# A change to a kernel

A Trainium2 kernel in raw Bass. Each change is traced through the code before it is run; then its result is given, and at the end why.

## The inputs

From the reference program:

~~~python
kernel_name = 'mk_cond_resid_d2_seqx_r4_52c477'
_drawn_inputs = setup_inputs
def setup_inputs(seed: int=0):
    np.random.seed(seed)
    _w = jnp.asarray
    def _rec_inputs():
        import jax
        import jax.numpy as jnp
        _rk = jax.random.key(seed)
        x = -0.000125 + 0.9999 * jax.random.normal(jax.random.fold_in(_rk, 1), (8, 256, 1024), jnp.float32)
        _lenS = 256 - jax.random.randint(jax.random.fold_in(_rk, 7), (8,), 0, max(1, 256 // 4) + 1, jnp.int32)
        _lenS2 = 256 - jax.random.randint(jax.random.fold_in(_rk, 8), (8,), 0, max(1, 256 // 4) + 1, jnp.int32)
        itok_B_0_7 = jax.random.randint(jax.random.fold_in(_rk, 11), (8,), 0, 8, jnp.int32)
        itok_B_0_15 = jax.random.randint(jax.random.fold_in(_rk, 12), (8,), 0, 16, jnp.int32)
        return (x, itok_B_0_7, itok_B_0_15)
    x, itok_B_0_7, itok_B_0_15 = _rec_inputs()
    def _L0_cond_setup():
        import jax, jax.numpy as jnp
        import numpy as np
        TOP_K = 2
        LANG_BIAS = 5.0
        SCALING = 32.0 / 16.0
        LANGUAGE_PAD_ID = -1
        key = jax.random.key(seed)
        ks = jax.random.split(key, 6)
        B, T, D, O, E, R = (4, 512, 1024, 1024, 8, 16)
        x = jax.random.normal(ks[0], (B, T, D), dtype=jnp.float32)
        language_ids = jax.random.randint(ks[1], (B,), 0, E).astype(jnp.int64)
        W = jax.random.normal(ks[2], (O, D), dtype=jnp.float32) * (1.0 / np.sqrt(D))
        Wr = jax.random.normal(ks[3], (E, D), dtype=jnp.float32) * (1.0 / np.sqrt(D))
        A = jax.random.normal(ks[4], (E, R, D), dtype=jnp.float32) * (1.0 / np.sqrt(D))
        Bm = jax.random.normal(ks[5], (O, R), dtype=jnp.float32) * 0.0
        Bm = jnp.broadcast_to(Bm, (E, O, R)) + jax.random.normal(ks[5], (E, O, R), dtype=jnp.float32) * 0.02
        return {'x': x, 'language_ids': language_ids, 'W': W, 'Wr': Wr, 'A': A, 'B': Bm}
    _L0_cond_all = _L0_cond_setup()
    _L0_cond_in = {k: v for k, v in _L0_cond_all.items() if k in ('W', 'Wr', 'A', 'B')}
    del _L0_cond_all
    def _L1_cond_setup():
        import jax, jax.numpy as jnp
        import numpy as np
        MAX_LORAS = 16
        IN, OUT = (1024, 1024)
        B, S = (8, 512)
        key = jax.random.key(seed)
        k1, k2, k3 = jax.random.split(key, 3)
        x = jax.random.normal(k1, (B, S, IN), dtype=jnp.float32)
        adapter_ids = jax.random.randint(k2, (B,), 0, MAX_LORAS)
        weight = jax.random.normal(k3, (MAX_LORAS, OUT, IN), dtype=jnp.float32) * 0.02
        return {'x': x, 'adapter_ids': adapter_ids, 'weight': weight}
    _L1_cond_all = _L1_cond_setup()
    _L1_cond_in = {k: v for k, v in _L1_cond_all.items() if k in ('weight',)}
    del _L1_cond_all
    return {'x': x, 'itok_B_0_7': itok_B_0_7, 'itok_B_0_15': itok_B_0_15, 'L0_cond_W': _L0_cond_in['W'], 'L0_cond_Wr': _L0_cond_in['Wr'], 'L0_cond_A': _L0_cond_in['A'], 'L0_cond_B': _L0_cond_in['B'], 'L1_cond_weight': _L1_cond_in['weight']}
def setup_inputs(seed=0):
    import zlib
    import numpy as np
    out = dict(_drawn_inputs(seed))
    spreads = {}
    factors = {'L0_cond_Wr': 4.977}
    for name, (base, spread) in spreads.items():
        noise = np.random.default_rng([zlib.crc32(name.encode()), seed]).standard_normal(out[name].shape)
        drawn = base * np.exp(spread * noise) if base else spread * noise
        out[name] = jnp.asarray(drawn.astype(out[name].dtype))
    for name, factor in factors.items():
        out[name] = (out[name] * factor).astype(out[name].dtype)
    return out
~~~

## The kernel

This version passes the check below. Parts that the changes do not touch are left out, as marked.

~~~python
import concourse.bass as bass
from concourse import mybir
from contextlib import ExitStack
def cond_resid_kernel(nc, x, lang_ids, adapter_ids, w0, wr, a, b, w1, out):
    F32 = mybir.dt.float32
    F32R = mybir.dt.float32r
    I32 = mybir.dt.int32
    U32 = mybir.dt.uint32
    ALU = mybir.AluOpType
    ACT = mybir.ActivationFunctionType
    NB, T, D = x.shape
    E, R, _ = a.shape
    NA = w1.shape[0]
    P = 128
    Q = 4
    S = P // Q
    DQ = D // Q
    M = D // P
    HM = M // 2
    HALF = 512
    XT = HALF // P
    TT = T // P
    SPANS = NB * T // (2 * HALF)
    ER = E * R
    FC = ER + E
# ... lines 26 to 29 left out
    assert ER == P and M == 8 and T == 2 * P and SPANS == 2 and HALF == HM * P
# ... lines 31 to 40 left out
        return 16 * (7 * s + AT[i]) + (12 + k + 1 if by_tile(s, i) else HM * (k + 1))
    def x_item(s, h, t):
        return ("x", s, h, t)
    GROUPS = 3
    NW1 = NB * M
    L1_OUTS = NB * 2 * TT
    OUTS = 4
    KEPT = 4
    DRAINED = 2
    RAW = 3
# ... lines 51 to 58 stand in the diff
    SLOT["ah", 0] = SLOT["ah", 1]
# ... lines 60 to 67 stand in the diff
    FILLS, BEFORE = {}, {}
    for s in range(RAW1):
        here = [item for item in [("ah", 1)] + LOADS + [("w1", n) for n in range(NW1)] if SLOT[item] == s]
# ... lines 71 to 79 stand in the diff
    for i in (4, 3):
        PIECES += [("u", i, r) for r in range(HM)] + [("x", 0, i, k) for k in range(HM)]
        PIECES += [("bd",)] if i == 4 else []
# ... lines 83 to 89 stand in the diff
    for s in range(SPANS):
        for i in ORDER:
            if s == 0 and i in (1, 2):
                continue
            for k in range(HM):
                UNITS += [(s, i, k, low) for low in range(2 if i in (1, 2, 6) else 1)]
    UNIT_AT = {u: n for n, u in enumerate(UNITS)}
    x_rows = x.rearrange("n t d -> (n t) d")
    out_rows = out.rearrange("n t d -> (n t) d")
    a_rows = a.rearrange("e r d -> (e r) d")
    w1_rows = w1.rearrange("n o i -> (n o) i")
    b_rows = b.rearrange("e (p j) r -> e p j r", p=P)
    x1_kept = nc.dram_tensor("x1_kept", [NB, P, M, T], F32, kind="Internal").ap()
    ctx = ExitStack()
    with ctx:
        def sb(name, shape, dt=F32):
            return ctx.enter_context(nc.sbuf_tensor(name, shape, dt))
        def sem(name):
            return ctx.enter_context(nc.semaphore(name))
        OP = HM * HALF
        W_SHAPE, X_SHAPE, RING_SHAPE, B_SHAPE = [P, 10 * OP], [P, M, D], [P, RING, HALF], [P, 2, D]
# ... lines 111 to 123 left out
        bd_hi, bd_lo = sb("bd_hi", [ER, HALF], F32R), sb("bd_lo", [ER, HALF], F32R)
        gT_hi, gT_lo = (lora_g[:, low].rearrange("p (h f) -> p h f", h=2) for low in range(2))
        fac = sb("fac", [P, M, ER + S])
# ... lines 127 to 135 left out
        GT = 2 * XT
# ... lines 137 to 145 left out
        banks = ctx.enter_context(nc.psum_tensor("banks", [P, 8, HALF], F32))
# ... lines 147 to 154 left out
        def u_part(i, r, low):
            if low and i in (7, 5, 4, 3):
                return quarter_w(i, r, turned_w)
            return u_whole(i, low)[:, r]
        early_hi = weights[:, op_at("7h"):op_at("7h") + 2 * OP].rearrange("p (m f) -> p m f", m=M)
        early_lo = weights[:, op_at("6h"):op_at("6h") + 2 * OP].rearrange("p (m f) -> p m f", m=M)
# ... lines 161 to 165 left out
        def quarter_x(h, m, of=tokens_f):
            return of[:, h * XT:(h + 1) * XT, m * P:(m + 1) * P]
        def half_x(h, t, last):
            return tokens_f[:, h * XT + t, last * HALF:(last + 1) * HALF]
# ... lines 170 to 172 left out
        def unit(s, i, k, low, of=ring):
            return of[:, UNIT_AT[s, i, k, low] % RING].rearrange("p (t f) -> p t f", t=XT)
        def x_part(s, i, k, low):
            if s == 0 and i in (1, 2):
                return (early_lo if low else early_hi)[:, (HM if i == 2 else 0) + k].rearrange("p (t f) -> p t f", t=XT)
            if low and i in (7, 5, 4, 3):
                return own_place(i, k, tokens)
            return unit(s, i, k, low)
# ... lines 181 to 183 left out
        def sides(p):
            kind = p[0]
            if kind in ("xl", "xr"):
                t, h = p[1], kind == "xr"
                cut, ms = slice(t * P, (t + 1) * P), slice(h * HM, (h + 1) * HM)
                return (half_x(0, t, h).rearrange("p (m f) -> p m f", m=HM), early_hi[:, ms, cut], early_lo[:, ms, cut])
            if kind in ("wl", "wr"):
                i, r = (1, p[1]) if kind == "wl" else (2, p[1])
                return turned_wf[:, r, (i - 1) * HALF:i * HALF], u_whole(i, 0)[:, r], u_whole(i, 1)[:, r]
            if kind == "b":
                return b_whole, bT_hi, bT_lo
            if kind == "bd":
                return bd_sum, bd_hi[:], bd_lo[:]
            if kind == "u":
                _, i, r = p
                return s2_sum(r) if i == 6 else quarter_w(i, r), u_part(i, r, 0), u_part(i, r, 1)
# ... lines 200 to 205 left out
            return src, x_part(s, i, k, 0), x_part(s, i, k, 1)
        def main_bank(s, r):
            return banks[:, (4 * s + r) % 8, :]
# ... lines 209 to 220 left out
        def kept_slot(e):
            if e >= quarter_at(1, "12", 0):
                return lora_b_f[:].rearrange("p a (b f) -> p (a b) f", b=2)[:, e % KEPT]
            return stage[:].rearrange("p a (b f) -> p (a b) f", b=2)[:, e % KEPT]
        wr_raw = sums2[:, 0, 0:2 * P]
        spare = stage[:].rearrange("p s f -> p (s f)")
        h_all = spare[:, 0:GT * FC].rearrange("p (j f) -> p j f", j=GT)
        def scratch(k):
            at = GT * FC + k * GT * E
            return spare[:, at:at + GT * E].rearrange("p (j e) -> p j e", j=GT)
# ... lines 231 to 237 stand in the diff
        pool_lo_done = sem("pool_lo_done")
        wr_loaded = sem("wr_loaded")
        lang_loaded = sem("lang_loaded")
        adapters_loaded = sem("adapters_loaded")
        wr_zeroed = sem("wr_zeroed")
        consts = sem("consts")
        ones_added = sem("ones_added")
        transposed = sem("transposed")
        fac_done = sem("fac_done")
        setup = sem("setup")
# ... lines 248 to 259 left out
        hi_done = sem("hi_done")
        lo_done = sem("lo_done")
        steps = sem("steps")
# ... lines 263 to 291 left out
        def featured_at(s, h, t):
            return GT * s + XT * h + t
        def w1_part(g, low):
# ... lines 295 to 297 left out
            return weights[:, at:at + 2 * OP].rearrange("p (m f) -> p m f", m=M)
# ... lines 299 to 306 left out
        def x1_place(row, low, of=tokens):
            at = (row % 2) * XT + (0 if low else 2)
# ... lines 309 to 329 left out
        def result_parts(o):
            parts = 2 if o == L1_OUTS - 1 else 1
            return [slice(n * HALF // parts, (n + 1) * HALF // parts) for n in range(parts)]
        def l1_bank(o):
            return banks[:, (o + 4) % 8, :]
        def x_raw(t):
            return turned_wf[:, HM + t]
        def fill(engine, slot, rows, signal, parts=range(Q), j=slice(0, DQ)):
            for c in parts:
                engine.dma_start(raw_tile(slot)[c * S:(c + 1) * S, :].rearrange("p (q j) -> p q j", q=Q)[:, :, j],
                                 rows[:, :, c * DQ:(c + 1) * DQ][:, :, j]).then_inc(signal, 16)
        def fill_x(engine, pair, h, parts=range(Q)):
            rows = x_rows[pair * 2 * P:(pair + 1) * 2 * P, :].rearrange("(n s) d -> s n d", s=S)
            for c in parts:
# ... lines 344 to 351 stand in the diff
        def w0_rows(m):
            return w0.rearrange("(q m s) d -> m s q d", m=M, s=S)[m]
        block = ctx.enter_context(nc.Block())
        @block.sync
        def _(sp):
            def load(item):
                slot = SLOT[item]
                if BEFORE[item] == ("b",):
                    sp.wait_ge(b_turned, 1)
                elif BEFORE[item]:
                    sp.wait_ge(transposed, TURN_AT[BEFORE[item]] + 1)
                if item[0] == "b":
                    for e in range(E):
                        sp.dma_start(raw_tile(slot).rearrange("p (j e r) -> p e j r", j=M, e=E)[:, e],
                                     b_rows[e]).then_inc(b_loaded, 16)
                elif item[0] == "x":
                    t0 = item[1] * 2 * HALF + item[2] * HALF + item[3] * P
                    fill(sp, slot, x_rows[t0:t0 + P, :].rearrange("(q s) d -> s q d", s=S), raw_loaded[slot])
                else:
                    fill(sp, slot, w0_rows(item[1]), raw_loaded[slot])
            def load_w1(n):
                item = ("w1", n)
                if BEFORE[item]:
                    sp.wait_ge(transposed, TURN_AT[BEFORE[item]] + 1)
                else:
                    sp.wait_ge(steps, product_end(1, 3))
# ... lines 378 to 392 stand in the diff
            ids = [sp.value_load(adapters[0:1, r:r + 1], min_val=0, max_val=NA - 1) for r in range(NB)]
            for n in range(NW1):
                load_w1(n)
        @block.gpsimd
        def _(pool):
            nc.gpsimd.memset(wr_raw, 0.0).then_inc(wr_zeroed, 1)
            nc.gpsimd.memset(ident[:], 0.0).then_inc(consts, 1)
            nc.gpsimd.iota(iota_i[:], [[1, E]], base=0, channel_multiplier=0).then_inc(consts, 1)
            pool.wait_ge(consts, 1)
            nc.gpsimd.affine_select(out=ident[:], in_=ident[:], compare_op=ALU.not_equal, fill=1.0, base=0,
                                    pattern=[[-1, P]], channel_multiplier=1).then_inc(consts, 1)
            pool.wait_ge(wr_zeroed, 1)
            for c in range(Q):
                pool.dma_start(wr_raw[c * S:c * S + E, :], wr[:, c * DQ:(c + 1) * DQ]).then_inc(wr_loaded, 16)
            pool.wait_ge(consts, 3)
            nc.gpsimd.tensor_copy(iota_f[:], iota_i[:]).then_inc(setup, 1)
            def add_ones(item):
                m = item[1] % M
                spot = raw_tile(SLOT[item]).rearrange("p (q j) -> p q j", q=Q)[:, :, m * S:(m + 1) * S]
                pool.wait_ge(raw_loaded[SLOT[item]], FILLS[item] * (Q * 16))
                nc.gpsimd.tensor_tensor(spot, spot, ident[:].rearrange("p (q j) -> p q j", q=Q), ALU.add)\
                    .then_inc(ones_added, 1)
            def make_t1(t):
                pool.wait_ge(transposed, TURN_AT[x_item(0, 1, t)] + 1)
                pool.wait_ge(featured, featured_at(0, 0, t) + 1)
                if t == 0:
                    pool.wait_ge(lo_done, LOW_AT["wr", 0] + 1)
# ... lines 420 to 423 left out
            def make_s3(r):
                pool.wait_ge(transposed, TURN_AT["w", HM + r] + 1)
                pool.wait_ge(lo_done, LOW_AT["wl", r] + 1)
                if r == 0:
                    pool.wait_ge(t2_done, XT)
                else:
                    pool.wait_ge(s2_done, r)
                a11, a21 = quarter_w(7, r), quarter_w(5, r)
                nc.gpsimd.tensor_tensor(a11, a11, a21, ALU.subtract).then_inc(s3_done, 1)
            def low(p):
                pool.wait_ge(hi_done, PIECE_AT[p] + 1)
                src, high_part, low_part = sides(p)
# ... lines 436 to 449 stand in the diff
                make_s3(r)
            for n in range(NW1):
                add_ones(("w1", n))
        @block.vector
        def _(dve):
            def turn_half(item):
                kind, h = item[0], item[-1]
                ms = slice(h * HM, (h + 1) * HM)
                if kind == "ah":
                    dve.wait_ge(a_loaded[h], Q * 16)
                    nc.vector.transpose(fac[:, :, 0:ER].rearrange("p m (q s) -> p q m s", q=Q)[:, :, ms],
                                        raw_tile(SLOT[item]).rearrange("p (q m j) -> p q m j", q=Q, m=M)[:, :, ms])\
                        .then_inc(transposed, 1)
                    return
                n = item[1]
                if kind == "xh":
# ... lines 466 to 472 stand in the diff
            def turn(item):
                src = raw_tile(SLOT[item])
                if item[0] == "w":
                    if item[1] < HM:
                        dve.wait_ge(w_loaded[item[1]], Q * 16)
                    else:
                        dve.wait_ge(raw_loaded[SLOT[item]], FILLS[item] * (Q * 16))
                    dst = turned_wf[:, item[1]]
                else:
                    dve.wait_ge(raw_loaded[SLOT[item]], FILLS[item] * (Q * 16))
                if item[0] == "x":
                    if item[1] == 1:
                        dve.wait_ge(steps, product_end(0, 3 if item[2] else 4))
                    dst = tokens_f[:, item[2] * XT + item[3]]
# ... lines 487 to 493 stand in the diff
                dve.wait_ge(hi_done, PIECE_AT[p] + 1)
                if p[0] == "u" and p[1] == 4:
                    dve.wait_ge(s1_done, p[2] + 1)
                if p[0] == "u" and p[1] == 7:
                    dve.wait_ge(s2_done, p[2] + 1)
                if p[0] == "x" and p[2] == 3:
                    dve.wait_ge(t3_done, (p[1] + 1) * XT)
                _, high_part, low_part = sides(p)
                nc.vector.tensor_tensor(low_part, sides(p)[0], high_part.bitcast(F32), ALU.subtract).then_inc(lo_done, 1)
            def lows(kind, *which):
                for r in range(HM):
                    low((kind, *which, r))
            def make_t1(s, t):
                dve.wait_ge(transposed, TURN_AT[x_item(s, 1, t)] + 1)
                dve.wait_ge(featured, featured_at(s, 0, t) + 1)
                dve.wait_ge(lo_done, LOW_AT["x", 1, 1, HM - 1] + 1)
                nc.vector.tensor_tensor(half_x(0, t, 0), half_x(1, t, 0), half_x(0, t, 0), ALU.subtract)\
                    .then_inc(t1_done, 1)
            def make_t2(s, k):
# ... lines 513 to 516 left out
                else:
                    dve.wait_ge(t1_done, 2 * XT)
                    dve.wait_ge(steps, k_end(*UNITS[UNIT_AT[1, 6, k, 1] - RING][0:3]))
                    dst, b22, t1 = unit(1, 6, k, 1, ring_f), quarter_x(1, HM + k), quarter_x(0, k)
                nc.vector.tensor_tensor(dst, b22, t1, ALU.subtract).then_inc(t2_done, 1)
            def make_t3(s, t):
                dve.wait_ge(featured, featured_at(s, 1, t) + 1)
                dve.wait_ge(t1_done, s * XT + t + 1)
# ... lines 525 to 544 left out
            def make_s3(r):
                dve.wait_ge(transposed, TURN_AT["w", HM + r] + 1)
                dve.wait_ge(lo_done, LOW_AT["wl", r] + 1)
                a11, a21 = quarter_w(7, r), quarter_w(5, r)
                nc.vector.tensor_tensor(a11, a11, a21, ALU.subtract).then_inc(s3_done, 1)
            def make_s2(r):
                dve.wait_ge(s3_done, r + 1)
                dve.wait_ge(diagonal, HM + r + 1)
                nc.vector.tensor_tensor(s2_sum(r), quarter_w(4, r), quarter_w(7, r), ALU.subtract).then_inc(s2_done, 1)
            def make_gates(s):
# ... lines 555 to 557 left out
                nc.vector.tensor_tensor(
                    logits.rearrange("p (r t) e -> p r t e", t=TT),
                    h_all[:, :, ER:FC].rearrange("p (r t) e -> p r t e", t=TT),
# ... lines 561 to 593 left out
                h = h_all[:, :, 0:ER].rearrange("p j (e r) -> p j e r", e=E)
# ... lines 595 to 599 left out
            def add_p1(s, r):
                dve.wait_ge(steps, product_end(s, 2, r))
# ... lines 602 to 624 left out
            def turn_w1(n):
# ... lines 626 to 628 left out
                    dve.wait_ge(w1_ready, TURN_BEFORE[n] + 1)
                else:
                    dve.wait_ge(steps, product_end(1, 6 if TURN_SLOT[n] < 2 else 3))
                nc.vector.transpose(w1_turn(n).rearrange("p (m q s) -> p q m s", m=M, q=Q),
                                    raw_tile(SLOT[item]).rearrange("p (q m j) -> p q m j", q=Q, m=M))\
                    .then_inc(transposed, 1)
            def low_w1(n):
                dve.wait_ge(w1_hi_done, n + 1)
                nc.vector.tensor_tensor(w1_dest(n, 1), w1_turn(n).rearrange("p (m f) -> p m f", m=M),
                                        w1_dest(n, 0).bitcast(F32), ALU.subtract).then_inc(w1_ready, 1)
# ... lines 639 to 656 stand in the diff
            turn(("w", 3))
            low(("wl", 2))
            add_diagonal(3)
            low(("wl", 3))
            turn_half(("xh", 0, 1))
# ... lines 662 to 673 stand in the diff
            low(("wr", 0))
            turn(x_item(0, 1, 0))
            dve.wait_ge(setup, 3)
            nc.vector.tensor_scalar(bias[:], bias[:], LANG_BIAS, None, ALU.mult).then_inc(setup, 1)
            turn(x_item(0, 1, 1))
            make_t2(0, 0)
            turn(x_item(0, 1, 2))
            add_p1(0, 0)
            low(("x", 0, 6, 0))
            make_t2(0, 1)
            turn(x_item(0, 1, 3))
# ... lines 685 to 687 left out
            turn(("w", 4))
            add_diagonal(4)
            low(("x", 0, 6, 2))
            make_t2(0, 3)
            turn(("w", 5))
            add_diagonal(5)
            low(("x", 0, 6, 3))
            make_s2(0)
            turn(("w", 6))
            add_diagonal(6)
            low(("u", 6, 0))
            make_s2(1)
            turn(("w", 7))
            add_diagonal(7)
# ... lines 702 to 709 left out
            for t in range(1, XT):
# ... lines 711 to 736 left out
            def span(s):
# ... lines 738 to 750 left out
                else:
                    for t in range(XT):
# ... lines 753 to 768 left out
                if s == 0:
                    for t in range(XT):
                        turn(x_item(1, 0, t))
# ... lines 772 to 781 left out
            turn(x_item(1, 1, 0))
            for r in range(HM):
                add_up(0, "12", r)
            for t in range(1, XT):
                turn(x_item(1, 1, t))
            low(("x", 1, 1, 2))
            low(("x", 1, 1, 3))
            for t in range(XT):
                make_t1(1, t)
            make_gates(1)
            for t in range(XT):
# ... lines 793 to 809 left out
            turn_w1(8)
            turn_w1(9)
            low_w1(8)
            for n in range(10, NW1):
                turn_w1(n)
                low_w1(n - 1)
                if n > M + 2 and n % M == 2:
                    x1_low(n // M)
            low_w1(NW1 - 1)
# ... lines 819 to 826 stand in the diff
                kind = p[0]
                if kind in ("xl", "xr"):
                    act.wait_ge(transposed, TURN_AT["xh", p[1], int(kind == "xr")] + 1)
# ... lines 830 to 836 stand in the diff
                    act.wait_ge(bd_summed, 1)
                elif kind == "u":
                    _, i, r = p
                    if i == 6:
                        act.wait_ge(s2_done, r + 1)
                        act.wait_ge(steps, product_end(0, 1))
                    elif i == 7:
                        act.wait_ge(s3_done, r + 1)
                        act.wait_ge(steps, product_end(0, 1))
                    elif i == 5:
                        act.wait_ge(s1_done, r + 1)
                        act.wait_ge(steps, product_end(0, 2))
                    elif i == 4:
                        act.wait_ge(transposed, TURN_AT["w", HM + r] + 1)
                        act.wait_ge(t4_done, XT)
                    else:
                        act.wait_ge(s4_done, r + 1)
                        act.wait_ge(lo_done, LOW_AT["bd",] + 1)
                else:
# ... lines 856 to 858 left out
                    elif i == 7:
                        act.wait_ge(t3_done, (s + 1) * XT)
                    elif i == 5:
                        act.wait_ge(t1_done, (s + 1) * XT)
                    elif i == 4:
                        act.wait_ge(t4_done, s * HM + (HM if s == 0 else k + 1))
                    else:
                        act.wait_ge(transposed, TURN_AT[x_item(s, 1 if i == 3 else 0, XT - 1)] + 1)
                    if UNIT_AT[s, i, k, 0] >= RING:
                        last = UNITS[UNIT_AT[s, i, k, 0] - RING]
                        act.wait_ge(steps, k_end(*last[0:3]))
                    if i in (1, 2):
                        last = UNITS[UNIT_AT[s, i, k, 1] - RING]
                        act.wait_ge(steps, k_end(*last[0:3]))
                nc.scalar.activation(sides(p)[1], sides(p)[0], ACT.Copy).then_inc(hi_done, 1)
            def highs(kind, *which):
                for r in range(HM):
                    high((kind, *which, r))
            def copy_h(s, h):
                act.wait_ge(featured, featured_at(s, h, XT - 1) + 1)
# ... lines 879 to 881 left out
                nc.scalar.activation(h_all[:, h * XT:(h + 1) * XT, :].rearrange("p (k i) f -> p k (i f)", i=2),
# ... lines 883 to 891 left out
            def copy_p1(s, r):
                act.wait_ge(steps, product_end(s, 1, r))
                if s:
                    act.wait_ge(summed_up, added_at(0, "22", r) + 1)
                nc.scalar.activation(sums13[:, r], main_bank(s, r), ACT.Copy).then_inc(p1_copied, 1)
            def copy_u2(s, r):
                act.wait_ge(steps, product_end(s, 6, r))
                if s:
                    act.wait_ge(summed_up, added_at(0, "12", r) + 1)
                else:
                    act.wait_ge(s4_done, r + 1)
                    act.wait_ge(lo_done, LOW_AT["u", 6, r] + 1)
                nc.scalar.activation(sums2[:, r], main_bank(s, r), ACT.Copy).then_inc(u2_copied, 1)
            def copy_u3(s, r):
                act.wait_ge(steps, product_end(s, 7, r))
                act.wait_ge(summed_up, added_at(s, "11", r) + 1)
                nc.scalar.activation(sums13[:, r], main_bank(s, r), ACT.Copy).then_inc(u3_copied, 1)
# ... lines 909 to 921 left out
            def copy_c21(s, r):
# ... lines 923 to 925 left out
                nc.scalar.activation(kept_slot(e), main_bank(s, r), ACT.Copy).then_inc(c21_copied, 1)
            def load_x1(row):
                if row < 2:
                    act.wait_ge(steps, product_end(1, 4))
# ... lines 930 to 942 left out
            def x1_high(row):
                act.wait_ge(x1_loaded[row % 2], (row // 2 + 1) * 16)
                if row == 1:
                    act.wait_ge(steps, product_end(1, 3))
# ... lines 947 to 953 left out
            def high_w1(n):
                g = n // HM
                act.wait_ge(transposed, TURN_AT["w1", n] + 1)
                if g < GROUPS:
                    act.wait_ge(steps, product_end(1, (2, 4, 3)[g]))
                else:
                    act.wait_ge(l1_ready, (g - GROUPS + 1) * TT)
                nc.scalar.activation(w1_dest(n, 0), w1_turn(n).rearrange("p (m f) -> p m f", m=M), ACT.Copy)\
                    .then_inc(w1_hi_done, 1)
            def put_out(o):
# ... lines 964 to 970 left out
                dst = out_rows[row * T + t * P:row * T + (t + 1) * P, :]\
                    .rearrange("p (q h f) -> h p q f", q=Q, h=2)[half]
                parts = len(result_parts(o))
                for n in range(parts):
                    ks, fs = slice(n * HM // parts, (n + 1) * HM // parts), slice(n * P // parts, (n + 1) * P // parts)
                    act.wait_ge(l1_ready, o + n + 1)
                    nc.scalar.activation(sums13[:, s].rearrange("p (q k s) -> p q k s", q=Q, k=HM)[:, :, ks],
                                         l1_bank(o + n).rearrange("p (k q s) -> p q k s", q=Q, k=HM)[:, :, ks],
                                         ACT.Copy).then_inc(l1_copied, 1)
# ... lines 980 to 990 stand in the diff
            copy_p1(0, 1)
            high(("xr", 0))
            high(("xr", 1))
            copy_p1(0, 2)
            high(("xr", 2))
# ... lines 996 to 1001 stand in the diff
            high(("u", 6, 0))
            high(("u", 6, 1))
            high(("u", 6, 2))
            high(("u", 6, 3))
            copy_h(0, 1)
            for r in range(HM - 1):
                high(("u", 7, r))
            act.wait_ge(b_turned, 1)
            for q in range(Q):
                nc.scalar.activation(b_whole.rearrange("p (m q h j) -> p q m h j", m=M, q=Q, h=4)[:, q],
                                     b_ps().rearrange("p a f -> p (a f)")
                                     .rearrange("p (j q m h) -> p q m h j", j=M, q=Q, m=M)[:, q],
# ... lines 1014 to 1017 left out
            high(("u", 7, HM - 1))
            high(("b",))
            exponentials(0)
            high(("x", 0, 5, 0))
            copy_u2(0, HM - 1)
            gT_high(0)
            high(("u", 5, 0))
            for k in range(1, HM):
                high(("x", 0, 5, k))
            for r in range(1, HM):
                high(("u", 5, r))
# ... lines 1029 to 1032 left out
            def span(s):
# ... lines 1034 to 1043 left out
                if s == 0:
                    high(("bd",))
# ... lines 1046 to 1081 left out
            for o in range(L1_OUTS):
                for n in range(M + 2 + 2 * o, M + 2 + 2 * o + 2):
# ... lines 1084 to 1096 left out
        def _(pe):
# ... lines 1098 to 1100 left out
            def first_features(h):
                pe.wait_ge(fac_done, 1)
                pe.wait_ge(transposed, TURN_AT["ah", h] + 1)
                for t in range(XT):
                    pe.wait_ge(transposed, TURN_AT["xh", t, h] + 1)
                    xT = tokens_f[:, t].rearrange("p (m f) -> p m f", m=M)
                    ps = banks[:, feature_bank(0, 0, t), (t % 2) * FC:(t % 2 + 1) * FC]
                    for m in range(h * HM, (h + 1) * HM):
                        mm = nc.tensor.matmul(ps, xT[:, m, :], fac[:, m, 0:FC], start=m == 0 and t % 2 == 0,
                                              stop=m == M - 1, skip_group_check=True)
                    if h:
                        mm.then_inc(featured, 1)
            def features(s, h):
                for t in range(XT):
# ... lines 1115 to 1118 left out
                    pe.wait_ge(transposed, TURN_AT[x_item(s, h, t)] + 1)
                    xT = tokens_f[:, h * XT + t].rearrange("p (m f) -> p m f", m=M)
                    ps = banks[:, feature_bank(s, h, t), (t % 2) * FC:(t % 2 + 1) * FC]
                    for m in range(M):
                        mm = nc.tensor.matmul(ps, xT[:, m, :], fac[:, m, 0:FC], start=m == 0, stop=m == M - 1)
                    mm.then_inc(featured, 1)
            def step(s, i, k, r, bank, first):
                ps = bank.rearrange("p (t f) -> p t f", t=XT)
                u_hi, u_lo = (u_part(i, r, low)[:, k * P:(k + 1) * P] for low in range(2))
                x_hi, x_lo = x_part(s, i, k, 0), x_part(s, i, k, 1)
                nc.tensor.matmul(ps, u_hi, x_hi, start=first and k == 0, stop=False, skip_group_check=True)
                nc.tensor.matmul(ps, u_hi, x_lo, start=False, stop=False, skip_group_check=True)
                nc.tensor.matmul(ps, u_lo, x_hi, start=False, stop=k == HM - 1, skip_group_check=True)\
                    .then_inc(steps, 1)
            def lora(s, quarter, r):
                m = r + (HM if quarter[0] == "2" else 0)
                half = 1 if quarter[1] == "2" else 0
                ps = main_bank(s, r) if quarter == "21" else side_bank(s, r)
                c = slice(m * P, (m + 1) * P)
                b_hi, b_lo = (bd_hi[:, c], bd_lo[:, c]) if quarter == "12" else (bT_hi[:, c], bT_lo[:, c])
                nc.tensor.matmul(ps, b_hi, gT_hi[:, half, :], start=quarter == "11" and r < DRAINED,
                                 stop=False, skip_group_check=True)
                nc.tensor.matmul(ps, b_hi, gT_lo[:, half, :], start=False, stop=False, skip_group_check=True)
                nc.tensor.matmul(ps, b_lo, gT_hi[:, half, :], start=False, stop=True,
                                 skip_group_check=True).then_inc(lora_done, 1)
            def turn_b():
                pe.wait_ge(b_loaded, E * 16)
                pe.wait_ge(h_copied, 2)
                flat = raw_tile(SLOT["b",])
                for j in range(M):
# ... lines 1149 to 1151 left out
            def turn_gated(s):
                pe.wait_ge(gate_steps, (s + 1) * GATE_STEPS)
                pe.wait_ge(p1_added, DRAINED * (s + 1))
                if s == 0:
                    pe.wait_ge(b_copied, Q)
                for j in range(GT):
                    turn_g = nc.tensor.transpose(gT_ps(s)[:, j // XT, (j % XT) * P:(j % XT + 1) * P],
                                                 h_all[:, j, 0:ER], ident[:])
                turn_g.then_inc(gT_turned, 1)
            def whole_piece(s, i, k):
# ... lines 1162 to 1178 stand in the diff
                        step(0, 2, k, r, side_bank(0, r), True)
                features(0, 1)
                for r in range(HM):
                    pe.wait_ge(p1_copied, r + 1)
                    pe.wait_ge(lo_done, LOW_AT["u", 6, r] + 1)
                    for k in range(HM):
                        step(0, 6, k, r, main_bank(0, r), False)
                    if r == 1:
                        turn_b()
            def product_7():
                for r in range(HM):
                    if r == HM - 1:
                        turn_gated(0)
                    pe.wait_ge(lo_done, LOW_AT["u", 7, r] + 1)
                    pe.wait_ge(u2_copied, r + 1)
                    for k in range(HM):
                        if r == 0:
                            pe.wait_ge(lo_done, LOW_AT["x", 0, 7, k] + 1)
                        step(0, 7, k, r, main_bank(0, r), False)
            def product_5():
                for r in range(HM):
                    pe.wait_ge(lo_done, LOW_AT["u", 5, r] + 1)
                    pe.wait_ge(summed_up, added_at(0, "11", r) + 1)
                    for k in range(HM):
                        if r == 0 and k:
                            pe.wait_ge(lo_done, LOW_AT["x", 0, 5, k] + 1)
# ... lines 1205 to 1212 left out
            def span(s):
                if s:
                    product(s, 6, lambda r: pe.wait_ge(p1_copied, HM * s + r + 1), False, main_bank)
                    product(s, 7, lambda r: pe.wait_ge(u2_copied, HM * s + r + 1), False, main_bank, range(HM // 2))
                    turn_gated(s)
                    product(s, 7, None, False, main_bank, range(HM // 2, HM))
# ... lines 1219 to 1221 left out
                pe.wait_ge(lo_done, LOW_AT["b",] + 1)
# ... lines 1223 to 1230 left out
                product(s, 4, lambda r: pe.wait_ge(u3_copied, HM * s + r + 1), False, main_bank)
# ... lines 1232 to 1234 left out
                pe.wait_ge(lo_done, LOW_AT["bd",] + 1)
# ... lines 1236 to 1241 left out
            product(1, 1, lambda r: pe.wait_ge(summed_up, added_at(0, "12", r) + 1), True, main_bank)
            product(1, 2, lambda r: pe.wait_ge(h_copied, 3 + r // 2), True, side_bank)
            span(1)
            for row in range(NB):
                pe.wait_ge(x1_ready, 2 * (row + 1))
                for j in range(2):
                    g = 2 * row + j
                    pe.wait_ge(w1_ready, (g + 1) * HM)
                    for t in range(TT):
# ... lines 1251 to 1257 left out
                        tok = slice(t * P, (t + 1) * P)
                        for n, cols in enumerate(result_parts(o)):
                            if n:
                                pe.wait_ge(l1_copied, o + n - 7)
                            for m in range(M):
                                x_hi, x_lo = x1_part(row, 0)[:, m, tok], x1_part(row, 1)[:, m, tok]
                                w_hi, w_lo = w1_part(g, 0)[:, m, cols], w1_part(g, 1)[:, m, cols]
                                ps = l1_bank(o + n)[:, cols]
                                nc.tensor.matmul(ps, x_hi, w_hi, start=m == 0, stop=False)
                                nc.tensor.matmul(ps, x_hi, w_lo, start=False, stop=False)
                                mm = nc.tensor.matmul(ps, x_lo, w_hi, start=False, stop=m == M - 1)
                            mm.then_inc(l1_ready, 1)
_INS = ['x', 'itok_B_0_7', 'itok_B_0_15', 'L0_cond_W', 'L0_cond_Wr', 'L0_cond_A', 'L0_cond_B', 'L1_cond_weight']
_OUTS = [((8, 256, 1024), 'float32')]
def kernel(**inputs):
# ... lines 1273 to 1278 left out
    for name in _INS:
        a = _np.ascontiguousarray(inputs[name])
        arrays[f"in_{name}_dram"] = a
        args.append(nc.dram_tensor(f"in_{name}_dram", a.shape, _mybir.dt.from_np(a.dtype), kind="ExternalInput").ap())
    for i, (shape, dtype) in enumerate(_OUTS):
        dt = _mybir.dt.from_np(_np.dtype(dtype))
        args.append(nc.dram_tensor(f"out_{i}_dram", shape, dt, kind="ExternalOutput").ap())
# ... lines 1286 to 1289 left out
~~~

## The check

Each version is built for the chip and then run in the instruction-level simulator with its race detector on. The run must end, and the outputs must be finite and agree with the reference within bounds. A version can fail by a data race, a semaphore race, a deadlock, NaN or inf, wrong values, a read of memory that it has not written, or a refusal by the build. The simulator fills memory that was never written with NaN and refuses most reads of bytes that still belong to an earlier tile.

## Change 1, to the kernel above

~~~diff
--- before.py
+++ after.py
@@ -51,8 +51,9 @@
     RAW1 = 5
     EARLY = 9
     EARLY_TURNS = 8
-    FRONT = ([("xh", t, 0) for t in range(XT)] + [("ah", 0), ("wh", 0, 0)] + [("w", r) for r in range(1, HM)] +
-             [("xh", t, 1) for t in range(XT)] + [("ah", 1), ("wh", 0, 1)])
+    FRONT = ([("xh", 0, 0), ("xh", 1, 0), ("wh", 0, 0), ("ah", 0), ("xh", 2, 0), ("xh", 3, 0), ("wh", 1, 0)] +
+             [("w", r) for r in range(2, HM)] +
+             [("xh", 0, 1), ("xh", 1, 1), ("ah", 1), ("xh", 2, 1), ("xh", 3, 1), ("wh", 0, 1), ("wh", 1, 1)])
     LOADS = ([x_item(0, 1, t) for t in range(XT)] + [("w", m) for m in range(HM, M)] + [("b",)] +
              [x_item(1, h, t) for h in range(2) for t in range(XT)])
     SLOT = {item: k % RAW for k, item in enumerate([("ah", 1)] + LOADS)}
@@ -60,8 +61,9 @@
     for n in range(NW1):
         SLOT["w1", n] = (1 + len(LOADS) + n) % RAW if n < EARLY else (n - EARLY + RAW) % RAW1
     W0_PLACES = range(RAW, RAW + HM)
-    SLOT["wh", 0, 0] = SLOT["wh", 0, 1] = W0_PLACES[0]
-    for r in range(1, HM):
+    for r in range(2):
+        SLOT["wh", r, 0] = SLOT["wh", r, 1] = W0_PLACES[r]
+    for r in range(2, HM):
         SLOT["w", r] = W0_PLACES[r]
     ALL_LOADS = FRONT + LOADS + [("w1", n) for n in range(NW1)]
     TURN_AT = {item: k for k, item in enumerate(item for item in ALL_LOADS if item != ("b",))}
@@ -71,9 +73,9 @@
         for k, item in enumerate(here):
             FILLS[item] = sum(other not in (("ah", 1), ("b",)) for other in here[:k + 1])
             BEFORE[item] = here[k - 1] if k else None
-    PIECES = [("xl", t) for t in range(XT)] + [("wl", 0)]
-    PIECES += [(kind, r) for r in range(1, HM) for kind in ("wl", "wr")]
-    PIECES += [("xr", t) for t in range(XT)] + [("wr", 0)]
+    PIECES = [("xl", 0), ("xl", 1), ("wl", 0), ("xl", 2), ("xl", 3), ("wl", 1)]
+    PIECES += [(kind, r) for r in range(2, HM) for kind in ("wl", "wr")]
+    PIECES += [("xr", t) for t in range(XT)] + [("wr", 0), ("wr", 1)]
     PIECES += [("x", 0, 6, t) for t in range(XT)] + [("u", 6, r) for r in range(HM)]
     PIECES += [("u", 7, r) for r in range(HM - 1)] + [("x", 0, 7, k) for k in range(HM)] + [("u", 7, HM - 1), ("b",)]
     PIECES += [("x", 0, 5, 0), ("u", 5, 0)] + [("x", 0, 5, k) for k in range(1, HM)] + [("u", 5, r) for r in range(1, HM)]
@@ -83,7 +85,7 @@
     for i in ORDER:
         PIECES += [("x", 1, i, k) for k in range(HM)]
     PIECE_AT = {p: k for k, p in enumerate(PIECES)}
-    POOL_PIECES = [("xl", 1), ("xl", 2), ("wr", 1), ("wr", 2), ("wr", 3)]
+    POOL_PIECES = [("xl", 1), ("xl", 2), ("wr", 2), ("wr", 3), ("wr", 1)]
     LOW_AT = {p: k for k, p in enumerate(p for p in PIECES if p not in POOL_PIECES)}
     RING = 8
     UNITS = []
@@ -231,7 +233,7 @@
         logits, top, hot1, hot2, gates = (scratch(k) for k in range(5))
         raw_loaded = [sem(f"raw_loaded{s}") for s in range(RAW1)]
         x_loaded = [[sem(f"x{'lr'[h]}{pair}_loaded") for h in range(2)] for pair in range(2)]
-        w_half_loaded = [sem(f"w0{'lr'[h]}_loaded") for h in range(2)]
+        w_half_loaded = [[sem(f"w{r}{'lr'[h]}_loaded") for h in range(2)] for r in range(2)]
         w_loaded = [sem(f"w{r}_loaded") for r in range(HM)]
         a_loaded = [sem(f"a{'lr'[h]}_loaded") for h in range(2)]
         diagonal = sem("diagonal")
@@ -344,8 +346,8 @@
                 dst = turned_wf[c * S:(c + 1) * S, HM + 2 * pair:HM + 2 * pair + 2, :]
                 engine.dma_start(dst.rearrange("p t (q j) -> p (t q) j", q=Q)[:, :, h * P:(h + 1) * P],
                                  rows[:, :, c * DQ + h * P:c * DQ + (h + 1) * P]).then_inc(x_loaded[pair][h], 16)
-        def fill_w_half(engine, h, parts=range(Q)):
-            fill(engine, W0_PLACES[0], w0_rows(0), w_half_loaded[h], parts, slice(h * P, (h + 1) * P))
+        def fill_w_half(engine, r, h, parts=range(Q)):
+            fill(engine, W0_PLACES[r], w0_rows(r), w_half_loaded[r][h], parts, slice(h * P, (h + 1) * P))
         def fill_a_half(engine, h, parts=range(Q)):
             fill(engine, SLOT["ah", h], a_rows[:, :].rearrange("(q s) d -> s q d", s=S), a_loaded[h], parts,
                  slice(h * P, (h + 1) * P))
@@ -378,15 +380,17 @@
                 rows = w1_rows[bass.ds(ids[n // M] * D, D), :].rearrange("(q m s) d -> m s q d", m=M, s=S)[n % M]
                 fill(sp, SLOT[item], rows, raw_loaded[SLOT[item]])
             fill_x(sp, 0, 0, (0, 1))
+            fill_w_half(sp, 0, 0, (0, 1))
+            fill_a_half(sp, 0)
             fill_x(sp, 1, 0, (0, 1))
-            fill_a_half(sp, 0, (0, 1))
-            fill_w_half(sp, 0)
-            for r in range(1, HM):
+            fill_w_half(sp, 1, 0, (0, 1))
+            for r in range(2, HM):
                 fill(sp, W0_PLACES[r], w0_rows(r), w_loaded[r])
             fill_x(sp, 0, 1)
+            fill_a_half(sp, 1)
             fill_x(sp, 1, 1)
-            fill_a_half(sp, 1)
-            fill_w_half(sp, 1)
+            fill_w_half(sp, 0, 1)
+            fill_w_half(sp, 1, 1)
             for item in LOADS:
                 load(item)
             sp.wait_ge(adapters_loaded, 16)
@@ -436,14 +440,14 @@
                 nc.gpsimd.tensor_tensor(low_part, src, high_part.bitcast(F32), ALU.subtract).then_inc(pool_lo_done, 1)
             low(("xl", 1))
             low(("xl", 2))
-            pool.wait_ge(diagonal, 3)
-            low(("wr", 1))
+            pool.wait_ge(diagonal, 4)
+            low(("wr", 2))
             pool.wait_ge(lo_done, LOW_AT["wl", 3] + 1)
-            low(("wr", 2))
-            pool.wait_ge(lo_done, LOW_AT["xr", 1] + 1)
             low(("wr", 3))
             pool.wait_ge(lang_loaded, 16)
             nc.gpsimd.tensor_copy(lang_f[:], lang_i[:]).then_inc(setup, 1)
+            pool.wait_ge(transposed, TURN_AT["wh", 1, 1] + 1)
+            low(("wr", 1))
             for t in range(XT):
                 make_t1(t)
             for r in range(HM - 1):
@@ -466,7 +470,7 @@
                     dve.wait_ge(x_loaded[n // 2][h], Q * 16)
                     src, dst = x_raw(n), tokens_f[:, n]
                 else:
-                    dve.wait_ge(w_half_loaded[h], Q * 16)
+                    dve.wait_ge(w_half_loaded[n][h], Q * 16)
                     src, dst = raw_tile(SLOT[item]), turned_wf[:, n]
                 nc.vector.transpose(dst.rearrange("p (m q s) -> p q m s", m=M, q=Q)[:, :, ms],
                                     src.rearrange("p (q m j) -> p q m j", q=Q, m=M)[:, :, ms]).then_inc(transposed, 1)
@@ -487,7 +491,7 @@
                 nc.vector.transpose(dst.rearrange("p (m q s) -> p q m s", m=M, q=Q),
                                     src.rearrange("p (q m j) -> p q m j", q=Q, m=M)).then_inc(transposed, 1)
             def add_diagonal(m):
-                dve.wait_ge(transposed, TURN_AT[("w", m) if m else ("wh", 0, 0)] + 1)
+                dve.wait_ge(transposed, TURN_AT[("w", m) if m > 1 else ("wh", m, 0)] + 1)
                 ones = turned_wf[:, m, m * P:(m + 1) * P]
                 nc.vector.tensor_tensor(ones, ones, ident[:], ALU.add).then_inc(diagonal, 1)
             def low(p):
@@ -639,18 +643,18 @@
             turn_half(("xh", 0, 0))
             turn_half(("xh", 1, 0))
             low(("xl", 0))
-            turn_half(("xh", 2, 0))
-            turn_half(("xh", 3, 0))
-            turn_half(("ah", 0))
-            dve.wait_ge(wr_loaded, Q * 16)
-            nc.vector.transpose(fac[:, :, ER:ER + S], wr_raw.rearrange("p (m j) -> p m j", m=M)).then_inc(fac_done, 1)
             turn_half(("wh", 0, 0))
             dve.wait_ge(consts, 3)
             add_diagonal(0)
+            turn_half(("ah", 0))
+            low(("wl", 0))
+            dve.wait_ge(wr_loaded, Q * 16)
+            nc.vector.transpose(fac[:, :, ER:ER + S], wr_raw.rearrange("p (m j) -> p m j", m=M)).then_inc(fac_done, 1)
+            turn_half(("xh", 2, 0))
+            turn_half(("xh", 3, 0))
+            turn_half(("wh", 1, 0))
+            add_diagonal(1)
             low(("xl", 3))
-            low(("wl", 0))
-            turn(("w", 1))
-            add_diagonal(1)
             turn(("w", 2))
             low(("wl", 1))
             add_diagonal(2)
@@ -662,12 +666,13 @@
             turn_half(("xh", 1, 1))
             low(("xr", 0))
             low(("xr", 1))
+            turn_half(("ah", 1))
             turn_half(("xh", 2, 1))
             turn_half(("xh", 3, 1))
             low(("xr", 2))
-            turn_half(("ah", 1))
             turn_half(("wh", 0, 1))
             low(("xr", 3))
+            turn_half(("wh", 1, 1))
             dve.wait_ge(setup, 2)
             nc.vector.tensor_tensor(bias[:], iota_f[:].unsqueeze(1).to_broadcast([P, NB, E]),
                                     lang_f[:].unsqueeze(2).to_broadcast([P, NB, E]), ALU.is_equal).then_inc(setup, 1)
@@ -819,8 +824,9 @@
         @block.scalar
         def _(act):
             fill_x(act, 0, 0, (2, 3))
+            fill_w_half(act, 0, 0, (2, 3))
             fill_x(act, 1, 0, (2, 3))
-            fill_a_half(act, 0, (2, 3))
+            fill_w_half(act, 1, 0, (2, 3))
             act.wait_ge(consts, 3)
             nc.scalar.activation(second[:], ident[:, 0:GT], ACT.Copy)
             def high(p):
@@ -830,7 +836,7 @@
                 elif kind == "wl":
                     act.wait_ge(diagonal, p[1] + 1)
                 elif kind == "wr":
-                    act.wait_ge(transposed, TURN_AT[("w", p[1]) if p[1] else ("wh", 0, 1)] + 1)
+                    act.wait_ge(transposed, TURN_AT[("w", p[1]) if p[1] > 1 else ("wh", p[1], 1)] + 1)
                 elif kind == "b":
                     act.wait_ge(b_copied, Q)
                 elif kind == "bd":
@@ -980,11 +986,14 @@
                     act.wait_ge(l1_copied, o + n + 1)
                     act.dma_start(dst[:, :, fs], sums13[:, s].rearrange("p (q f) -> p q f", q=Q)[:, :, fs])\
                         .then_inc(stored[s], 16)
-            for t in range(XT):
-                high(("xl", t))
+            high(("xl", 0))
+            high(("xl", 1))
             high(("wl", 0))
+            high(("xl", 2))
+            high(("xl", 3))
+            high(("wl", 1))
             act.dma_start(lang_i[:], lang_ids.partition_broadcast(P)).then_inc(lang_loaded, 16)
-            for r in range(1, HM):
+            for r in range(2, HM):
                 high(("wl", r))
                 high(("wr", r))
             copy_p1(0, 0)
@@ -996,6 +1005,7 @@
             high(("xr", 3))
             copy_p1(0, 3)
             high(("wr", 0))
+            high(("wr", 1))
             act.dma_start(adapters[:], adapter_ids.unsqueeze(0)).then_inc(adapters_loaded, 16)
             copy_h(0, 0)
             highs("x", 0, 6)
@@ -1162,17 +1172,39 @@
                 pe.wait_ge(lo_done, LOW_AT["x", s, i, HM - 1 if (s, i) == (0, 6) else k] + 1)
                 if s == 0 and k == 0:
                     pe.wait_ge(lo_done, LOW_AT["u", i, HM - 1] + 1)
+            def first_tiles(pair):
+                ps = main_bank(0, 0).rearrange("p (t f) -> p t f", t=XT)[:, 2 * pair:2 * pair + 2]
+                def one(k, w_low, x_low):
+                    u = u_part(1, 0, w_low)[:, k * P:(k + 1) * P]
+                    xs = x_part(0, 1, k, x_low)[:, 2 * pair:2 * pair + 2]
+                    return nc.tensor.matmul(ps, u, xs, start=pair == 0 and k == 0 and not w_low and not x_low,
+                                            stop=bool(x_low) and k == HM - 1, skip_group_check=True)
+                pe.wait_ge(hi_done, PIECE_AT[("xl", 3) if pair else ("wl", 0)] + 1)
+                for k in range(HM):
+                    one(k, 0, 0)
+                pe.wait_ge(lo_done, LOW_AT["wl", 0] + 1)
+                for k in range(HM):
+                    one(k, 1, 0)
+                pe.wait_ge(pool_lo_done, pair + 1)
+                if pair:
+                    pe.wait_ge(lo_done, LOW_AT["xl", 3] + 1)
+                for k in range(HM):
+                    mm = one(k, 0, 1)
+                    if pair:
+                        mm.then_inc(steps, 1)
             def first_products():
+                first_tiles(0)
                 first_features(0)
-                pe.wait_ge(pool_lo_done, 2)
-                for r in range(HM):
+                first_tiles(1)
+                for r in range(1, HM):
                     pe.wait_ge(lo_done, LOW_AT["wl", r] + 1)
                     for k in range(HM):
                         step(0, 1, k, r, main_bank(0, r), True)
                 first_features(1)
                 pe.wait_ge(lo_done, LOW_AT["wr", 0] + 1)
-                pe.wait_ge(pool_lo_done, len(POOL_PIECES))
                 for r in range(HM):
+                    if r == 1:
+                        pe.wait_ge(pool_lo_done, len(POOL_PIECES))
                     if r == DRAINED:
                         pe.wait_ge(h_copied, 1)
                     for k in range(HM):
~~~

### Trace

1. Diff inventory.
- FRONT, `SLOT`: w0 row tile 1 becomes two halves (`wh 1 0`, `wh 1 1`) in W0_PLACES[1]; turns are reordered.
- PIECES, POOL_PIECES: the order of hi/lo splits changes; the Pool list becomes xl1, xl2, wr2, wr3, wr1.
- `w_half_loaded` becomes a 2x2 semaphore list; `fill_w_half` takes r.
- SP and ACT fills: w0 and w1 left halves split two chunks each; `ah 0` entirely on SP; `ah 1` is moved earlier.
- Pool: the waits before wr2, wr3 and wr1 change.
- DVE: order, `turn_half` semaphore, `add_diagonal` wait.
- ACT: order of highs, wait of wr1.
- PE: `first_tiles` splits product 1, r=0 over two column halves of bank 0; the pool wait moves to r == 1.

2. Turn numbering. FRONT gives xh00=0, xh10=1, wh00=2, ah0=3, xh20=4, xh30=5, wh10=6, w2=7, w3=8, xh01=9, xh11=10, ah1=11, xh21=12, xh31=13, wh01=14, wh11=15. DVE issues xh00, xh10, wh00, ah0, xh20, xh30, wh10, w2, w3, xh01, xh11, ah1, xh21, xh31, wh01, wh11. The sequences agree; the `wr_raw` transpose increments `fac_done`, not `transposed`. Next is x_item(0,1,0)=16, as before (4+1+1+3+4+1+1=15 became 16, computed by the same enumerate).

3. High numbering. PIECES: xl0, xl1, wl0, xl2, xl3, wl1, wl2, wr2, wl3, wr3, xr0..xr3, wr0, wr1, then x06. ACT issues exactly this, with copies between. `hi_done` has ACT as its only incrementer, so each threshold names one piece.

4. Low numbering. Removing the Pool pieces leaves xl0=0, wl0=1, xl3=2, wl1=3, wl2=4, wl3=5, xr0=6, xr1=7, xr2=8, xr3=9, wr0=10. DVE issues xl0, wl0, xl3, wl1, wl2, wl3, xr0, xr1, xr2, xr3, wr0. Equal.

5. Do the DMA counts reach `Q * 16` = 64? w_half_loaded[0][0]: SP chunks 0,1 give 32, ACT chunks 2,3 give 32. w_half_loaded[1][0]: the same. Right halves: SP, all four chunks, 64 each. a_loaded[0]: SP alone now, 64, and ACT's call is removed, so no double count. x_loaded[1][0]: 32 + 32. Every wait asks for the full sum, which is what the Trainium skill's DMA page demands for landed data.

6. Does the right-half load of place 1 hit the left-half read? `slice(h * P, (h + 1) * P)` selects columns 0:128 or 128:256 of each q block. `turn_half` reads m in 0..3 of S=32, which is 0:128, for h=0. Disjoint. The destination columns are 0:512 of turned_wf[:, 1] for h=0 and 512:1024 for h=1, so `high(wl,1)` never meets the later turn.

7. Diagonal of tile 1: `add_diagonal(1)` waits for `transposed` at 7, the wh10 turn, and adds at columns 128:256, inside the left half. ACT's wl1 waits `diagonal` 2. ident was covered by `consts` 3 ahead of `add_diagonal(0)`.

8. Place 1 now stays live until wh11 is turned, formerly only until w1 was. Who might write those bytes in between? `raw_tile` is left out. Place 0 already lived through the wl, wr1..wr3 and xr splits and the p1 copies in the earlier code, yet that does not prove anything for place 1. The printed widths help: W0_PLACES are four 1024-wide tiles, the size of the ring (8 x 512). Ring writes start with `highs("x", 0, 6)`, which ACT issues after `high(("wr", 1))`, whose wait is `TURN_AT[...("wh", 1, 1)] + 1`. DVE's `low(("x", 0, 6, 0))` also comes after wh11, by its wait on `hi_done`, which ACT raises for that piece after `high(("wr", 1))`. The exact address stays unprinted; no printed writer between the two turns is shown to reach it.

9. Pool waits. wr2: `diagonal` 4 and hi_done 8. Its source, columns 512: of row 2, was turned at w2. wr3: lo_done 6 and hi_done 10. The removed wait `LOW_AT["xr", 1]` concerned no operand of wr3: `sides` reads turned_wf[:, 3, 512:] and writes row 3 of `u_whole(2, 1)`; the x pieces are in early_hi/early_lo. wr1: waits transposed 16 and hi_done 16. Covered.

10. Could a later in-place update of row 1's right quarter overtake Pool's late wr1 read? `make_s2` on DVE waits `s3_done`, which Pool raises for r=0..2 only after wr1. The s4 lines are left out; nothing printed puts s4 ahead of s3.

11. PE, pair 0. hi_done 3 gives xl0, xl1, wl0. x_hi slices `[:, 0:2]` are tiles 0 and 1. lo_done 2 gives wl0 low and, by order, xl0 low. pool_lo_done 1 gives xl1 low. Pair 1: hi_done 5 gives xl2, xl3; lo_done 2; pool 2 gives xl2 low; lo_done 3 gives xl3 low. All reads are written. Shapes: [P, 2, 128] against [P, 2, 128], 256 columns, within one bank.

12. PSUM bits. Pair 0, k=0 has start=True: by the Trainium skill's PSUM page this clears the bits of the whole bank and sets those of columns 0:256. k=1..3 accumulate. Pair 1 never starts: columns 256:512 have clear bits, so its first matmul overwrites and the rest add. Twelve matmuls per half: hi·hi, lo·hi, hi·lo over four k, the same terms as `step`. first_features(0) runs in between; does its start clear bank 0? In the earlier code the partial features survived product 1's starts in banks 0..3 until first_features(1), so they cannot be in these banks.

13. Counting `steps`. Only pair 1's last loop increments: 4, equal to four `step` calls of r=0. r=1..3 add 12, total 16. copy_p1(0,0) waits for r=0's end, when both halves are finished, so ACT does not read bank 0 under a PE write.

14. Product 1, r=1: lo_done 4 and in-order PE waits on pool 2 and lo 3 cover all four x lows. Product 2, r=0: lo_done 11 gives wr0 and all xr lows. Row 1 onwards needs Pool wr1..wr3, and pool_lo_done 5 stands before r == 1. Row 0 uses no Pool-made wr.

15. Cycles? DVE low wl0 needs ACT wl0, which needs diagonal 1, already issued. DVE low xl3 needs ACT xl3, which needs turns 5 and 6, issued. low wl3 needs hi_done 9, with diagonal 4 issued. low xr0 needs ACT past copy_p1(0,0) and (0,1): steps 8, needing PE through r=1, needing fac_done, ah0, pool 2 and lo 4, all before it on DVE. low xr2 needs copy_p1(0,2), steps 12, with wl2 low issued. wr1 on Pool waits wh11; DVE reaches it after low xr3, which needs hi_done 14, free of Pool's wr1. DVE's `setup` 2 is given by Pool's lang copy, placed before wr1; lang's DMA is issued by ACT after wl1. wr0 and wr1 highs precede copy_h(0,0), while copy_p1(0,3) needs only steps 16. PE's h_copied 1 wait follows the pool wait; ACT's copy_h(0,0) needs first_features(1), already issued. No cycle.

16. SP loads: the slot 0 reload waits for `ah 1` at transposed 12, exactly the ah1 turn; moving it earlier is sound because both raw halves are read by then. FILLS do not count `ah 1`, as before.

17. Weighing. All three numberings match their issue orders, the semaphore totals hold, and the split accumulation obeys the bits. The riskiest new access is pair 1's startless accumulation into bank 0, closed by `start=pair == 0 and k == 0 ...` clearing the whole bank; the longer life of place 1 is next, with an unprinted address, guarded by the wh11 wait ahead of later ACT writes. The forecast is a pass.

Verdict before the run: it passes the check (chance of passing: 87 in 100).

### Result

The version passed the check.

## Why change 1 passed

A near version deadlocked:

~~~text
DeadlockException: Deadlock detected!
simulate(): machine quiescent with 51 timeline(s) still parked — deadlock:
  core 0 I-106: parked on SemWait { wait: SyncWait { sync_type: semaphore, id: 127, ant_name: Some("transposed"), wait_mode: sem_ge_imm, wait_value: Some(17), wait_reg: None }, receive_overhead_ns: 0 }
  core 0 I-1639: parked on SemWait { wait: SyncWait { sync_type: semaphore, id: 143, ant_name: Some("lo_done"), wait_mode: sem_ge_imm, wait_value: Some(11), wait_reg: None }, receive_overhead_ns: 8 }
[cut]
~~~

From that version to this one:

~~~diff
--- before.py
+++ after.py
@@ -64,5 +64,5 @@
     for r in range(2):
         SLOT["wh", r, 0] = SLOT["wh", r, 1] = W0_PLACES[r]
-    for r in range(1, HM):
+    for r in range(2, HM):
         SLOT["w", r] = W0_PLACES[r]
     ALL_LOADS = FRONT + LOADS + [("w1", n) for n in range(NW1)]
@@ -445,8 +445,8 @@
             pool.wait_ge(lo_done, LOW_AT["wl", 3] + 1)
             low(("wr", 3))
-            pool.wait_ge(lo_done, LOW_AT["wr", 0] + 1)
-            low(("wr", 1))
             pool.wait_ge(lang_loaded, 16)
             nc.gpsimd.tensor_copy(lang_f[:], lang_i[:]).then_inc(setup, 1)
+            pool.wait_ge(transposed, TURN_AT["wh", 1, 1] + 1)
+            low(("wr", 1))
             for t in range(XT):
                 make_t1(t)
~~~

The easiest place to break is Pool's late `wr1` split against DVE's `dve.wait_ge(setup, 2)`. Pool gives `setup` 2 through the `lang_f` copy. DVE waits for it after `turn_half(("wh", 1, 1))` and before `low(("wr", 0))`, which makes `lo_done` 11.

The near version put `pool.wait_ge(lo_done, LOW_AT["wr", 0] + 1)`, value 11, ahead of the `lang_f` copy. Pool then waited for DVE's eleventh low, while DVE waited for Pool's copy. The code alone gives this cycle.

The message fits. `transposed` stops at 16, so a wait for 17 parks; it is likely SP's load of `x_item(0, 1, 3)`, which follows the turn of `x_item(0, 1, 0)`. The wait on `lo_done` 11 is Pool's or PE's equal wait before product 2; the message does not say which.

Here the copy stands before `low(("wr", 1))`, and that split waits only for `TURN_AT["wh", 1, 1] + 1` = 16 and `hi_done` 16. DVE issues that turn before its `setup` wait, and no ACT high up to `wr1` waits for Pool's `wr1`. The `range(1, HM)` against `range(2, HM)` difference only adds an unused key `("w", 1)`.

The split product also holds: by the PSUM page, pair 0's start clears the whole bank's bits, so pair 1 overwrites first and then adds.

The trace in hindsight. Step 15 decided it: "DVE's `setup` 2 is given by Pool's lang copy, placed before wr1", with `wr1` waiting for `wh11`. Step 17 ranked other accesses as riskier.

False: step 2, "x_item(0,1,0)=16, as before"; the earlier index was 15, as its own sum shows. False: step 15, "fac_done, ah0, pool 2 and lo 4, all before it on DVE"; `pool_lo_done` 2 comes from Pool's `xl1` and `xl2`, which nothing later on DVE holds back.

Step 8 rested on unprinted addresses of place 1, and step 12 inferred the feature banks, whose function is left out. The passing run settles both for the simulator only; nothing on the chip was run.

To carry over. When work is moved between or along in-order engine queues, list what each queue still owes behind every new wait: a wait on another engine's later count must not stand ahead of an increment that engine needs first, even one for unrelated data such as `lang_f`.
